# A change to a kernel

A Trainium2 kernel in raw Bass. Each change is traced through the code before it is run; then its result is given, and at the end why.

## The inputs

From the reference program:

~~~python
kernel_name = 'mk_adaln_d1_jaxref_r4_600426'
_drawn_inputs = setup_inputs
def setup_inputs(seed: int=0):
    np.random.seed(seed)
    _w = jnp.asarray
    def _L0_attn_setup():
        import jax, jax.numpy as jnp
        import numpy as np
        D_MODEL = 256
        N_HEADS = 16
        D_HEAD = 64
        B, S = (8, 256)
        EPS = 1.1920929e-07
        key = jax.random.key(seed)
        k1, k2, k3 = jax.random.split(key, 3)
        x = jax.random.normal(k1, (B, S, D_MODEL), dtype=jnp.float32)
        W_qkv = jax.random.normal(k2, (3 * N_HEADS * D_HEAD, D_MODEL), dtype=jnp.float32) * 0.02
        b_qkv = jnp.zeros((3 * N_HEADS * D_HEAD,), dtype=jnp.float32)
        W_o = jax.random.normal(k3, (D_MODEL, N_HEADS * D_HEAD), dtype=jnp.float32) * 0.02
        b_o = jnp.zeros((D_MODEL,), dtype=jnp.float32)
        return {'x': x, 'W_qkv': W_qkv, 'b_qkv': b_qkv, 'W_o': W_o, 'b_o': b_o}
    _L0_attn_in = _L0_attn_setup()
    def _L0_ffn_setup():
        import jax, jax.numpy as jnp
        import numpy as np
        B, S, D, H, E = (8, 512, 256, 1024, 16)
        key = jax.random.key(seed)
        ks = jax.random.split(key, 4)
        sd = 1.0 / np.sqrt(D).astype(np.float32)
        sh = 1.0 / np.sqrt(H).astype(np.float32)
        return {'x': jax.random.normal(ks[0], (B, S, D), jnp.float32), 'Wg': jax.random.normal(ks[1], (D, E), jnp.float32) * sd, 'bg': jnp.zeros((E,), jnp.float32), 'W1': jax.random.normal(ks[2], (E, D, H), jnp.float32) * sd, 'b1': jnp.zeros((E, H), jnp.float32), 'W2': jax.random.normal(ks[3], (E, H, D), jnp.float32) * sh, 'b2': jnp.zeros((E, D), jnp.float32)}
    _L0_ffn_in = _L0_ffn_setup()
    _L0_c = _w((lambda *s: np.random.randn(*s).astype(np.float32) * 0.05)(4, 256))
    _L0_wmod = _w((lambda *s: np.random.randn(*s).astype(np.float32) * 0.05)(256, 6 * 256) * 256 ** (-0.5))
    _d = {'L0_attn_x': _L0_attn_in['x'], 'L0_attn_W_qkv': _L0_attn_in['W_qkv'], 'L0_attn_b_qkv': _L0_attn_in['b_qkv'], 'L0_attn_W_o': _L0_attn_in['W_o'], 'L0_attn_b_o': _L0_attn_in['b_o'], 'L0_ffn_Wg': _L0_ffn_in['Wg'], 'L0_ffn_bg': _L0_ffn_in['bg'], 'L0_ffn_W1': _L0_ffn_in['W1'], 'L0_ffn_b1': _L0_ffn_in['b1'], 'L0_ffn_W2': _L0_ffn_in['W2'], 'L0_ffn_b2': _L0_ffn_in['b2'], 'L0_c': _L0_c, 'L0_wmod': _L0_wmod}
    _x0 = _d['L0_attn_x']
    _d['L0_attn_x'] = jax.random.normal(jax.random.fold_in(jax.random.key(seed), 1), (4, 1024, 256), dtype=_x0.dtype)
    del _x0
    return _d
def setup_inputs(seed=0):
    import zlib
    import numpy as np
    out = dict(_drawn_inputs(seed))
    spreads = {'L0_attn_b_qkv': (0.0, 0.333),
     'L0_attn_b_o': (0.0, 0.296),
     'L0_ffn_bg': (0.0, 0.501),
     'L0_ffn_b1': (0.0, 0.8),
     'L0_ffn_b2': (0.0, 0.8)}
    factors = {'L0_attn_W_qkv': 4.907}
    for name, (base, spread) in spreads.items():
        noise = np.random.default_rng([zlib.crc32(name.encode()), seed]).standard_normal(out[name].shape)
        drawn = base * np.exp(spread * noise) if base else spread * noise
        out[name] = jnp.asarray(drawn.astype(out[name].dtype))
    for name, factor in factors.items():
        out[name] = (out[name] * factor).astype(out[name].dtype)
    return out
~~~

## The kernel

This version passes the check below. Parts that the changes do not touch are left out, as marked.

~~~python
from contextlib import ExitStack
import concourse.bass as bass
from concourse import mybir
P = 128
B, S, D = 4, 1024, 256
H, DH = 16, 64
PAIRS = H // 2
NG = B * PAIRS
TPB = S // P
NT = B * TPB
NC = D // P
NE, HID = 16, 1024
NM = HID // P
CAP = B * S // NE
HALF = 512
LAG = PAIRS + 1
QKV = 3 * P
WROW = NC * QKV + 2
LN_EPS = 1e-5
RMS_EPS = 1.1920929e-07
BIG = 3.0e38
FAR = float(1 << 20)
ROW = 2 * D + 8
TOKEN, GATE = 2 * D, 2 * D + 1
NW = 4
HS = 8
FILL = 8
ALU = mybir.AluOpType
ACT = mybir.ActivationFunctionType
AX = mybir.AxisListType
# ... lines 31 to 33 left out
ONE = 1
SA, CA, GA, SB, CB, GB = range(6)
RISES = {
# ... lines 37 to 47 left out
    def __init__(self, seg, b, j, pp, before, since):
        self.seg, self.b, self.j, self.pp, self.before, self.since = seg, b, j, pp, before, since
        self.i = 2 * j + pp
        self.g = b * PAIRS - 1 + self.i
        self.tile = self.g - LAG
        self.att_par, self.proj_par = 1 - pp, pp
    def has(self, part):
        return part in self.seg
    def n(self, name):
        per = sum(v for k, v in RISES[name].items() if k in self.seg)
        return self.before[name] + per * self.since
    def of(self, name, k):
        return self.n(name) + k
PROJECTIONS = {0: ("q", 0), 1: ("q", 1), 2: ("k", 0), 3: ("k", 1), 4: ("v", 0), 6: ("v", 1)}
SEGS = [
# ... lines 63 to 68 left out
    (2, 0, 4, (0, 1), ("att", "proj", "ln", "post")),
    (3, 0, 4, (0, 1), ("att", "proj", "post")),
    (4, 0, 1, (0,), ("att", "post")),
    (4, 0, 1, (1,), ("post",)),
    (4, 1, 5, (0, 1), ("post",)),
]
def rises_before(k):
    done = {name: ONE for name in RISES}
    for b, j0, j1, halves, parts in SEGS[:k]:
        steps = (j1 - j0) * len(halves)
        for name, per in RISES.items():
            done[name] += steps * sum(v for part, v in per.items() if part in parts)
    return done
def run_steps(eng, body):
    for k, (b, j0, j1, halves, parts) in enumerate(SEGS):
        before = rises_before(k)
        if j1 - j0 == 1:
            for n, pp in enumerate(halves):
                body(Step(parts, b, j0, pp, before, n))
        else:
            with eng.Fori(j0, j1) as j:
                for pp in halves:
                    body(Step(parts, b, j, pp, before, 2 * (j - j0) + pp))
TOTAL = rises_before(len(SEGS))
def start_counters(eng, sems):
    for x in sems:
        eng.sem_inc(x, ONE)
def settle(eng, passed):
    eng.sem_inc(passed, 1)
def qk_count(st):
    return 8 * 16 * (st.b * PAIRS // 2 + st.j + st.pp)
def zx_count(st):
    return 32 * (st.b * PAIRS // 2 + st.j - (LAG + 1) // 2 + 1)
# ... lines 102 to 109 left out
def adaln_block(nc, x_d, wqkv_d, bv_d, wo_d, bo_d, wg_d, bg_d, w1_d, b1_d, w2_d, b2_d, c_d, wmod_d, out_d):
    keep = ExitStack()
    with keep:
        def dram(name, shape, dt=F32):
            return nc.dram_tensor(name, shape, dt, kind="Internal").ap()
        def sb(name, shape, dt=F32, stack=keep):
            return stack.enter_context(nc.sbuf_tensor(name, shape, dt))
        def sem(name):
            return keep.enter_context(nc.semaphore(name))
        mod_s = dram("mod_s", [B, 6 * D])
        z_s = dram("z_s", [NG, P, S])
        xh_s = dram("xh_s", [NT, P, 2 * D])
        slots_s = dram("slots_s", [NE * CAP, ROW])
        ident = sb("ident", [P, P])
        modB = sb("modB", [P, B, 6, D])
        logits = sb("logits", [P, NT, NE])
        slot_u = sb("slot_u", [P, NT], U32)
        gates = sb("gates", [P, NT])
        mhalf = sb("mhalf", [P, 1])
        woT = sb("woT", [P, PAIRS, D])
        boB = sb("boB", [P, D])
        wg = sb("wg", [P, NC, NE])
        bgB = sb("bgB", [P, NE])
        zt = sb("zt", [P, 2, PAIRS, P])
# ... lines 134 to 143 left out
        att = ExitStack()
        E = sb("E", [P, 2, 2, S], stack=att)
        QS = sb("QS", [P, 2, 2, S], F32R, stack=att)
        KS = sb("KS", [P, 2, 2, 2, S], F32R, stack=att)
        XQ = sb("XQ", [P, 2, S], F32R, stack=att)
        XK = sb("XK", [P, 2, S], F32R, stack=att)
        V = sb("V", [P, 2, TPB, P], stack=att)
# ... lines 151 to 155 left out
        hTh = sb("hTh", [P, 2, NC, S], F32R, stack=att)
        hTl = sb("hTl", [P, 2, NC, S], F32R, stack=att)
        W = sb("W", [P, WROW], stack=att)
# ... lines 159 to 162 left out
        zs = sb("zs", [P, S], stack=att)
        xln = sb("xln", [P, 2, D], stack=att)
# ... lines 165 to 181 left out
        sgn = zs[0:B, 0:2 * D].rearrange("p (a d) -> p a d", a=2)
        blank = KS[:, :, :, :, :].bitcast(F32).rearrange("p a b c t -> p (a b c t)")[:, 0:FILL * ROW]
        att.close()
        moe = ExitStack()
        keep.enter_context(moe)
        hs = sb("hs", [P, HS, ROW])
        W1 = sb("W1", [P, NW, NC, HID])
        W2 = sb("W2", [P, NW, NM, D])
        b1t = sb("b1t", [P, NW, NM])
        b2B = sb("b2B", [P, NW, D])
        xb = sb("xb", [P, NW, 2, ROW])
        tri = sb("tri", [P, P])
        ones = sb("ones", [P, P])
        revj = sb("revj", [P, NE])
        ebase = sb("ebase", [P, NE])
        ra = sb("ra", [P, NT, NE])
        rb = sb("rb", [P, NT, NE])
        rc = sb("rc", [P, NT, NE])
        oh = sb("oh", [P, NT, NE])
        base = sb("base", [P, NT, NE])
        r1 = sb("r1", [P, NT])
        r2 = sb("r2", [P, NT])
        r3 = sb("r3", [P, NT])
        r4 = sb("r4", [P, NT])
        keepm = sb("keepm", [P, NT])
        ext = sb("ext", [P, NT, ROW - 2 * D])
        idx = sb("idx", [P, HS], U32)
        tok = sb("tok", [P, 2, 2], U32)
        bT = sb("bT", [P, 2, NC, CAP])
        hh = sb("hh", [P, 2, NM, CAP])
        grow = sb("grow", [P, 2, D])
        yb = sb("yb", [P, 2, 2, D])
        SC = [keep.enter_context(nc.psum_tensor(f"SC{h}", [P, S], F32)) for h in range(2)]
        Z = keep.enter_context(nc.psum_tensor("Z", [P, S], F32))
        XA = keep.enter_context(nc.psum_tensor("XA", [P, HALF], F32))
        XB = keep.enter_context(nc.psum_tensor("XB", [P, HALF], F32))
# ... lines 218 to 221 left out
        exp_done = [sem(f"exp_done{h}") for h in range(2)]
        auxa_full, auxa_free = s["auxa"], sem("auxa_free")
        auxb_full, auxb_free = s["auxb"], sem("auxb_free")
# ... lines 225 to 228 left out
        z_out = sem("z_out")
        post_out = [sem(f"post_out{k}") for k in range(2)]
# ... lines 231 to 242 left out
        filled = sem("filled")
        moe_const = sem("moe_const")
        route = sem("route")
        route_exp0 = sem("route_exp0")
        route_exp = sem("route_exp")
        onehot = sem("onehot")
        prefix_mm = sem("prefix_mm")
        routed = sem("routed")
        hs_in = [sem(f"hs_in{k}") for k in range(HS)]
        idx_ok = sem("idx_ok")
        ext_ok = sem("ext_ok")
        scattered = [sem(f"scattered{k}") for k in range(HS)]
        we_in = [sem(f"we_in{k}") for k in range(NW)]
# ... lines 256 to 264 left out
        out_done = [sem(f"out_done{k}") for k in range(2)]
        sp_passed, dve_passed, pool_passed = sem("sp_passed"), sem("dve_passed"), sem("pool_passed")
        block = keep.enter_context(nc.Block())
        @block.sync
        def _(sp):
            start_counters(sp, [*post_out])
            sp.dma_start(cT[:, :], c_d).then_inc(mod_in, 16)
# ... lines 272 to 282 left out
            sp.dma_start(modB[:, :, :, :].rearrange("p b k d -> p (b k d)"),
                         mod_s.rearrange("b n -> (b n)").unsqueeze(0).broadcast_to([P, B * 6 * D])).then_inc(modb_in, 16)
            sp.wait_ge(blank_set, 2)
            for k in range(NE * CAP // P // FILL):
                sp.dma_start(slots_s[k * FILL * P:(k + 1) * FILL * P, :].rearrange("(p i) w -> p (i w)", i=FILL), blank).then_inc(filled, 16)
            def step(st):
                g = st.g
                if st.has("post"):
                    t = st.tile
                    bt = t // TPB
                    tt = t % TPB
                    sp.wait_ge(z_out, 16 * (g - 1 if st.has("att") else NG))
                    settle(sp, sp_passed)
                    sp.wait_ge(s["x1"], st.n("x1"))
                    settle(sp, sp_passed)
                    sp.dma_start(zt[:, st.pp, :, :],
                                 z_s[bass.ds(bt * PAIRS, PAIRS), :, bass.ds(tt * P, P)].rearrange("c p t -> p c t")).then_inc(zx_in[st.pp], 16)
                    sp.dma_start(xp[:, st.pp, :], x_d[t]).then_inc(zx_in[st.pp], 16)
                if st.has("proj"):
                    sp.wait_ge(s["wsplit"], st.of("wsplit", 1))
                    settle(sp, sp_passed)
                    sp.dma_start(W[:, :], wqkv_d[(st.i + 1) % PAIRS]).then_inc(w_in, 16)
                if st.has("ln"):
                    sp.wait_ge(s["xn"], st.n("xn"))
# ... lines 307 to 325 left out
                if st.has("post"):
                    sp.wait_ge(s["x1"], st.of("x1", 1))
                    settle(sp, sp_passed)
                    sp.dma_start(xh_s[t][:, D:2 * D], x1[:, st.pp, :]).then_inc(post_out[st.pp], 16)
                    sp.dma_start(out_d[t], x1[:, st.pp, :]).then_inc(post_out[st.pp], 16)
                    sp.wait_ge(s["h2"], st.of("h2", 1))
                    settle(sp, sp_passed)
                    sp.dma_start(xh_s[t][:, 0:D], h2[:, st.pp, :]).then_inc(post_out[st.pp], 16)
            run_steps(sp, step)
            sp.wait_ge(s["pv"], TOTAL["pv"])
            settle(sp, sp_passed)
            sp.wait_ge(s["zevac"], TOTAL["zevac"])
            settle(sp, sp_passed)
            sp.wait_ge(z_out, 16 * NG)
            settle(sp, sp_passed)
            def load_expert(e, pp):
                sp.dma_start(W1[:, pp, :, :], w1_d[e].rearrange("(c p) n -> p c n", p=P)).then_inc(we_in[pp], 16)
                sp.dma_start(W2[:, pp, :, :], w2_d[e].rearrange("(m p) n -> p m n", p=P)).then_inc(we_in[pp], 16)
                sp.dma_start(b1t[:, pp, :], b1_d[e]).then_inc(we_in[pp], 16)
                sp.dma_start(b2B[:, pp, :], b2_d[e].unsqueeze(0).broadcast_to([P, D])).then_inc(we_in[pp], 16)
            def load_slots(e, pp):
                sp.dma_start(xb[:, pp, :, :], slots_s[bass.ds(e * CAP, CAP), :].rearrange("(i p) d -> p i d", p=P)).then_inc(xb_in[pp], 16)
            for k in range(NW):
                load_expert(k, k)
            for k in range(2):
                sp.wait_ge(post_out[k], 48 * NT // 2 + ONE)
                settle(sp, sp_passed)
            for k in range(HS):
                sp.dma_start(hs[:, k, 0:2 * D], xh_s[k]).then_inc(hs_in[k], 16)
            with sp.Fori(1, NT // HS) as j:
                for k in range(HS):
                    sp.wait_ge(scattered[k], 16 * j)
                    settle(sp, sp_passed)
                    sp.dma_start(hs[:, k, 0:2 * D], xh_s[HS * j + k]).then_inc(hs_in[k], 16)
            for k in range(HS):
                sp.wait_ge(scattered[k], 16 * NT // HS)
            for k in range(NW):
                load_slots(k, k)
            with sp.Fori(1, NE // NW) as j:
                for k in range(NW):
                    e = NW * j + k
                    sp.wait_ge(y_mm, e - NW + 1 + ONE)
                    settle(sp, sp_passed)
                    sp.wait_ge(y_done, e - NW + 1 + ONE)
                    settle(sp, sp_passed)
                    sp.wait_ge(tok_ok, e - NW + 1)
                    settle(sp, sp_passed)
                    load_slots(e, k)
                    load_expert(e, k)
        @block.tensor
        def _(pe):
            start_counters(pe, [*scores_done, s["pv"], auxa_full, auxb_full, y_mm])
# ... lines 378 to 472 left out
                if st.has("att"):
                    weigh(TPB - 1)
            run_steps(pe, step)
            pe.wait_ge(onehot, 1)
            pe.wait_ge(moe_const, 6)
            flat = oh[:, :, :].rearrange("p t e -> p (t e)")
            pe.matmul(XA[:, :], tri[:, :], flat, start=True, stop=True)
            pe.matmul(XB[:, :], ones[:, :], flat, start=True, stop=True).then_inc(prefix_mm, 1)
            pe.wait_ge(routed, 1)
            xbT = [XA, XB]
            hid = [SC[0][:, 0:HALF], SC[0][:, HALF:S], SC[1][:, 0:HALF], SC[1][:, HALF:S]]
            yps = [Z[:, 0:HALF], Z[:, HALF:S]]
            def hidden(e, j, k):
                pe.wait_ge(we_in[k], 64 * (j + 1))
                pe.wait_ge(bT_done, e + 1)
                for m in range(4):
# ... lines 489 to 524 left out
        def _(act):
# ... lines 526 to 528 left out
            def step(st):
# ... lines 530 to 562 left out
                if st.has("att"):
                    act.wait_ge(s["pv"], st.of("pv", TPB))
                    act.wait_ge(z_out, 16 * st.g)
                    act.activation(zs[:, :], Z[:, :], ACT.Copy).then_inc(s["zevac"], 1)
                    act.wait_ge(s["zevac"], st.of("zevac", 1))
                    act.dma_start(z_s[st.g], zs[:, :]).then_inc(z_out, 16)
            run_steps(act, step)
            act.wait_ge(route_exp0, 1)
            act.activation(rb[:, :, :], ra[:, :, :], ACT.Exp).then_inc(route_exp, 1)
            hid = [SC[0][:, 0:HALF], SC[0][:, HALF:S], SC[1][:, 0:HALF], SC[1][:, HALF:S]]
            xbT = [XA, XB]
            def rows(e, k):
                act.wait_ge(xbT_mm, e + 1)
                act.activation(bT[:, k % 2, :, :], xbT[k % 2][:, :].rearrange("p (c t) -> p c t", c=NC), ACT.Copy).then_inc(bT_done, 1)
            def hidden(e, k):
                if not isinstance(e, int) or e > 1:
                    act.wait_ge(y_mm, e - 1 + ONE)
                for m in (0, 2):
                    act.wait_ge(hid_mm[m], e + 1)
                    for half in range(2):
                        last = act.activation(hh[:, k % 2, 2 * m + half, :], hid[m][:, half * CAP:(half + 1) * CAP], ACT.Relu,
                                              bias=b1t[:, k, 2 * m + half:2 * m + half + 1])
                    last.then_inc(hid_done[m], 1)
            def expert(j, k):
                e = NW * j + k
                if not isinstance(e, int) or e + 1 < NE:
                    hidden(e + 1, (k + 1) % NW)
                if not isinstance(e, int) or e + 2 < NE:
                    rows(e + 2, (k + 2) % NW)
# ... lines 592 to 596 left out
        def _(dve):
# ... lines 598 to 630 left out
                def link(ins):
                    links[0] += 1
                    ins.then_inc(s["dlink"], 1)
                    dve.wait_ge(s["dlink"], st.of("dlink", links[0]))
# ... lines 635 to 728 left out
            steps = [0]
            def link(ins):
                steps[0] += 1
                ins.then_inc(route, 1)
                dve.wait_ge(route, steps[0])
            def wide(a):
                return a.unsqueeze(2).broadcast_to([P, NT, NE])
            def each(a):
                return a.unsqueeze(1).broadcast_to([P, NT, NE])
            dve.wait_ge(auxb_free, TOTAL["auxb"])
            dve.wait_ge(moe_const, 6)
            link(dve.tensor_reduce(r1[:, :], logits[:, :, :], AX.X, ALU.max))
            dve.tensor_tensor(ra[:, :, :], logits[:, :, :], wide(r1[:, :]), ALU.subtract).then_inc(route_exp0, 1)
            dve.wait_ge(route_exp0, 1)
            link(dve.tensor_scalar(rc[:, :, :], ra[:, :, :], 0.0, None, ALU.is_ge))
            link(dve.tensor_tensor(rc[:, :, :], rc[:, :, :], each(revj[:, :]), ALU.mult))
            link(dve.tensor_reduce(r2[:, :], rc[:, :, :], AX.X, ALU.max))
            dve.tensor_tensor(oh[:, :, :], rc[:, :, :], wide(r2[:, :]), ALU.is_equal).then_inc(onehot, 1)
            dve.wait_ge(route_exp, 1)
            link(dve.tensor_reduce(r3[:, :], rb[:, :, :], AX.X, ALU.add))
            link(dve.reciprocal(r3[:, :], r3[:, :]))
            dve.wait_ge(onehot, 1)
            link(dve.tensor_tensor(rc[:, :, :], oh[:, :, :], each(ebase[:, :]), ALU.mult))
            link(dve.tensor_reduce(r4[:, :], rc[:, :, :], AX.X, ALU.add))
            dve.wait_ge(prefix_mm, 1)
            link(dve.memset(base[:, 0, :], 0.0))
            tot = XB[:, :].rearrange("p (t e) -> p t e", t=NT)
            for t in range(1, NT):
                link(dve.tensor_tensor(base[:, t, :], base[:, t - 1, :], tot[:, t - 1, :], ALU.add))
            link(dve.tensor_tensor(ra[:, :, :], XA[:, :].rearrange("p (t e) -> p t e", t=NT), base[:, :, :], ALU.add))
            link(dve.tensor_tensor(ra[:, :, :], ra[:, :, :], oh[:, :, :], ALU.mult))
            link(dve.tensor_reduce(r1[:, :], ra[:, :, :], AX.X, ALU.add))
            link(dve.tensor_scalar(keepm[:, :], r1[:, :], float(CAP), None, ALU.is_lt))
            link(dve.tensor_tensor(gates[:, :], r3[:, :], keepm[:, :], ALU.mult))
            link(dve.tensor_tensor(r1[:, :], r1[:, :], r4[:, :], ALU.add))
            link(dve.tensor_scalar(r2[:, :], keepm[:, :], -FAR, FAR, ALU.mult, ALU.add))
            link(dve.tensor_tensor(slot_u[:, :], r1[:, :], r2[:, :], ALU.add))
            for b in range(B):
                part = slice(b * TPB, (b + 1) * TPB)
                last = dve.tensor_copy(ext[:, part, 1 + b:2 + b], gates[:, part].unsqueeze(2))
                if b + 1 < B:
                    link(last)
            last.then_inc(routed, 1)
            hid = [SC[0][:, 0:HALF], SC[0][:, HALF:S], SC[1][:, 0:HALF], SC[1][:, HALF:S]]
            def hidden(e, k):
                if not isinstance(e, int) or e > 1:
                    dve.wait_ge(y_mm, e - 1 + ONE)
                for m in (1, 3):
                    dve.wait_ge(hid_mm[m], e + 1)
                    for half in range(2):
                        last = dve.tensor_scalar(hh[:, k % 2, 2 * m + half, :], hid[m][:, half * CAP:(half + 1) * CAP],
                                                 b1t[:, k, 2 * m + half:2 * m + half + 1], 0.0, ALU.add, ALU.max)
                    last.then_inc(hid_done[m], 1)
            FIN = 2 * B + 2
# ... lines 783 to 812 left out
        def _(pool):
# ... lines 814 to 829 left out
            def last_split(par):
                return pool.tensor_tensor(Wl[:, par, :], W[:, 0:NC * QKV], Wh[:, par, :].bitcast(F32), ALU.subtract)
# ... lines 832 to 834 left out
                def link(ins):
                    links[0] += 1
                    ins.then_inc(s["plink"], 1)
                    pool.wait_ge(s["plink"], st.of("plink", links[0]))
# ... lines 839 to 869 left out
            pool.wait_ge(setup_split, 1)
            last_split(0).then_inc(s["wsplit"], 1)
            run_steps(pool, step)
            pool.wait_ge(s["zevac"], TOTAL["zevac"])
            pool.wait_ge(z_out, 16 * NG)
            pool.memset(ext[:, :, :], 0.0).then_inc(moe_const, 1)
            pool.memset(ones[:, :], 1.0).then_inc(moe_const, 1)
            pool.wait_ge(moe_const, 2)
            pool.affine_select(tri[:, :], ones[:, :], pattern=[[1, P]], compare_op=ALU.is_gt, fill=0.0,
                               base=0, channel_multiplier=-1).then_inc(moe_const, 1)
            pool.iota(revj[:, :], pattern=[[-1, NE]], base=NE, channel_multiplier=0,
                      allow_small_or_imprecise_dtypes=True).then_inc(moe_const, 1)
            pool.iota(ebase[:, :], pattern=[[CAP, NE]], base=0, channel_multiplier=0,
                      allow_small_or_imprecise_dtypes=True).then_inc(moe_const, 1)
            pool.iota(ext[:, :, 0:1], pattern=[[P, NT]], base=0, channel_multiplier=1,
                      allow_small_or_imprecise_dtypes=True).then_inc(moe_const, 1)
            pool.wait_ge(routed, 1)
            def scatter(j):
                for k in range(HS):
                    if not isinstance(j, int):
                        pool.wait_ge(scattered[k], 16 * j)
                    settle(pool, pool_passed)
                    pool.tensor_copy(idx[:, k:k + 1], slot_u[:, bass.ds(HS * j + k, 1)]).then_inc(idx_ok, 1)
                    pool.tensor_copy(hs[:, k, 2 * D:ROW].unsqueeze(1), ext[:, bass.ds(HS * j + k, 1), :]).then_inc(ext_ok, 1)
                    pool.wait_ge(idx_ok, HS * j + k + 1)
                    pool.wait_ge(ext_ok, HS * j + k + 1)
                    pool.wait_ge(hs_in[k], 16 * (j + 1))
                    settle(pool, pool_passed)
                    pool.indirect_dma_start(slots_s, bass.IndirectOffsetOnAxis(idx[:, k:k + 1], 0), hs[:, k, :], None,
                                            bounds_check=NE * CAP - 1, oob_is_err=False).then_inc(scattered[k], 16)
            scatter(0)
            with pool.Fori(1, NT // HS) as j:
                scatter(j)
            out_rows = out_d.rearrange("t p d -> (t p) d")
            def expert(j, k):
                e = NW * j + k
                pool.wait_ge(xb_in[k], 16 * (j + 1))
# ... lines 907 to 919 left out
def kernel(**inputs):
# ... lines 921 to 943 left out
    for name, v in arrays.items():
        v = np.ascontiguousarray(v)
        feeds[f"in_{name}"] = v
        args.append(nc.dram_tensor(f"in_{name}", v.shape, mybir.dt.from_np(v.dtype), kind="ExternalInput").ap())
    args.append(nc.dram_tensor("out", [NT, P, D], F32, kind="ExternalOutput").ap())
# ... lines 949 to 952 left out
~~~

## The check

Each version is built for the chip and then run in the instruction-level simulator with its race detector on. The run must end, and the outputs must be finite and agree with the reference within bounds. A version can fail by a data race, a semaphore race, a deadlock, NaN or inf, wrong values, a read of memory that it has not written, or a refusal by the build. The simulator fills memory that was never written with NaN and refuses most reads of bytes that still belong to an earlier tile.

## Change 1, to the kernel above

~~~diff
--- before.py
+++ after.py
@@ -24,6 +24,10 @@
 TOKEN, GATE = 2 * D, 2 * D + 1
 NW = 4
 HS = 8
+TAIL = TPB + 1
+T0 = NT - TAIL
+GROUPS = [(0, 1)] + [(1 + 2 * k, 2) for k in range(TPB // 2)]
+LOTS = [(0, NT - TPB), (NT - TPB, NT)]
 FILL = 8
 ALU = mybir.AluOpType
 ACT = mybir.ActivationFunctionType
@@ -69,8 +73,6 @@
     (2, 0, 4, (0, 1), ("att", "proj", "ln", "post")),
     (3, 0, 4, (0, 1), ("att", "proj", "post")),
     (4, 0, 1, (0,), ("att", "post")),
-    (4, 0, 1, (1,), ("post",)),
-    (4, 1, 5, (0, 1), ("post",)),
 ]
 def rises_before(k):
     done = {name: ONE for name in RISES}
@@ -112,7 +114,13 @@
     with keep:
         def dram(name, shape, dt=F32):
             return nc.dram_tensor(name, shape, dt, kind="Internal").ap()
+        place, top = {}, [0]
         def sb(name, shape, dt=F32, stack=keep):
+            place[name] = top[0]
+            size = 4
+            for n in shape[1:]:
+                size *= n
+            top[0] += -(-size // 32) * 32
             return stack.enter_context(nc.sbuf_tensor(name, shape, dt))
         def sem(name):
             return keep.enter_context(nc.semaphore(name))
@@ -182,35 +190,46 @@
         sgn = zs[0:B, 0:2 * D].rearrange("p (a d) -> p a d", a=2)
         blank = KS[:, :, :, :, :].bitcast(F32).rearrange("p a b c t -> p (a b c t)")[:, 0:FILL * ROW]
         att.close()
-        moe = ExitStack()
-        keep.enter_context(moe)
-        hs = sb("hs", [P, HS, ROW])
+        top[0] = place["E"]
+        xb = sb("xb", [P, NW, 2, ROW])
+        hs = xb[:, :, :, :].rearrange("p a b w -> p (a b) w")
         W1 = sb("W1", [P, NW, NC, HID])
         W2 = sb("W2", [P, NW, NM, D])
         b1t = sb("b1t", [P, NW, NM])
         b2B = sb("b2B", [P, NW, D])
-        xb = sb("xb", [P, NW, 2, ROW])
+        ra = sb("ra", [P, NT, NE])
+        rb = sb("rb", [P, NT, NE])
+        rc = sb("rc", [P, NT, NE])
+        small = [sb(n, [P, NT]) for n in ("r1", "r2", "r3", "r4", "keepm")]
+        r1, r2, r3, r4, keepm = small
+        assert top[0] <= place["hTh"]
+        zA = hTh[:, :, :, :].bitcast(F32).rearrange("p a c t -> p (a c) t")
+        zB = hTl[:, :, :, :].bitcast(F32).rearrange("p a c t -> p (a c) t")
+        sb("left_below_z", [P, (place["hTh"] - top[0]) // 4])
+        hh = sb("hh", [P, 2, NM, CAP])
+        bT = sb("bT", [P, 2, NC, CAP])
+        grow = sb("grow", [P, 2, D])
+        yb = sb("yb", [P, 2, 2, D])
+        assert top[0] <= place["W"]
+        sb("left_below_w", [P, (place["W"] - top[0]) // 4])
+        th = sb("th", [P, TAIL, ROW])
+        assert top[0] <= place["zs"]
+        sb("left_zs", [P, (place["xln"] - top[0]) // 4])
         tri = sb("tri", [P, P])
         ones = sb("ones", [P, P])
         revj = sb("revj", [P, NE])
         ebase = sb("ebase", [P, NE])
-        ra = sb("ra", [P, NT, NE])
-        rb = sb("rb", [P, NT, NE])
-        rc = sb("rc", [P, NT, NE])
         oh = sb("oh", [P, NT, NE])
         base = sb("base", [P, NT, NE])
-        r1 = sb("r1", [P, NT])
-        r2 = sb("r2", [P, NT])
-        r3 = sb("r3", [P, NT])
-        r4 = sb("r4", [P, NT])
-        keepm = sb("keepm", [P, NT])
         ext = sb("ext", [P, NT, ROW - 2 * D])
         idx = sb("idx", [P, HS], U32)
         tok = sb("tok", [P, 2, 2], U32)
-        bT = sb("bT", [P, 2, NC, CAP])
-        hh = sb("hh", [P, 2, NM, CAP])
-        grow = sb("grow", [P, 2, D])
-        yb = sb("yb", [P, 2, 2, D])
+        tst = sb("tst", [P, 2, 6])
+        tmv = sb("tmv", [P, 2, 2])
+        tve = sb("tve", [P, 2])
+        trs = sb("trs", [P, 2])
+        tT = zt[:, 0, 0:2 * NC, :]
+        tp = zt[:, 0, 2 * NC:4 * NC, :].rearrange("p (q c) t -> p q (c t)", q=2)
         SC = [keep.enter_context(nc.psum_tensor(f"SC{h}", [P, S], F32)) for h in range(2)]
         Z = keep.enter_context(nc.psum_tensor("Z", [P, S], F32))
         XA = keep.enter_context(nc.psum_tensor("XA", [P, HALF], F32))
@@ -243,6 +262,19 @@
         filled = sem("filled")
         moe_const = sem("moe_const")
         route = sem("route")
+        tail_z0 = sem("tail_z0")
+        tail_z = sem("tail_z")
+        tail_x = sem("tail_x")
+        tail_wo = sem("tail_wo")
+        tail_ve = sem("tail_ve")
+        tail_rs = sem("tail_rs")
+        tail_h2 = sem("tail_h2")
+        tail_turned = sem("tail_turned")
+        tail_tT = sem("tail_tT")
+        tail_gates = sem("tail_gates")
+        tail_logged = sem("tail_logged")
+        tail_out = sem("tail_out")
+        tail_scattered = sem("tail_scattered")
         route_exp0 = sem("route_exp0")
         route_exp = sem("route_exp")
         onehot = sem("onehot")
@@ -265,6 +297,11 @@
         out_done = [sem(f"out_done{k}") for k in range(2)]
         sp_passed, dve_passed, pool_passed = sem("sp_passed"), sem("dve_passed"), sem("pool_passed")
         block = keep.enter_context(nc.Block())
+        def load_expert(eng, e, k):
+            eng.dma_start(W1[:, k, :, :], w1_d[e].rearrange("(c p) n -> p c n", p=P)).then_inc(we_in[k], 16)
+            eng.dma_start(W2[:, k, :, :], w2_d[e].rearrange("(m p) n -> p m n", p=P)).then_inc(we_in[k], 16)
+            eng.dma_start(b1t[:, k, :], b1_d[e]).then_inc(we_in[k], 16)
+            eng.dma_start(b2B[:, k, :], b2_d[e].unsqueeze(0).broadcast_to([P, D])).then_inc(we_in[k], 16)
         @block.sync
         def _(sp):
             start_counters(sp, [*post_out])
@@ -285,19 +322,35 @@
             sp.wait_ge(blank_set, 2)
             for k in range(NE * CAP // P // FILL):
                 sp.dma_start(slots_s[k * FILL * P:(k + 1) * FILL * P, :].rearrange("(p i) w -> p (i w)", i=FILL), blank).then_inc(filled, 16)
+            def load_tail(st):
+                sp.wait_ge(s["wsplit"], st.of("wsplit", 1))
+                sp.wait_ge(s["hi"], st.n("hi"))
+                sp.wait_ge(auxa_full, st.n("auxa"))
+                sp.wait_ge(auxb_full, st.n("auxb"))
+                sp.wait_ge(auxa_free, st.n("auxa"))
+                sp.wait_ge(auxb_free, st.n("auxb"))
+                b0, t0 = T0 // TPB, T0 % TPB
+                sp.dma_start(zt[:, 1, :, :], z_s[b0 * PAIRS:(b0 + 1) * PAIRS, :, t0 * P:(t0 + 1) * P].rearrange("c p t -> p c t")).then_inc(tail_z0, 16)
+                sp.dma_start(th[:, 0, D:2 * D], x_d[T0]).then_inc(tail_x, 16)
+                sp.dma_start(th[:, 1:TAIL, D:2 * D], x_d[T0 + 1:NT].rearrange("t p d -> p t d")).then_inc(tail_x, 16)
+                sp.dma_start(zA, z_s[NG - PAIRS:NG - 4].rearrange("c p t -> p c t")).then_inc(tail_z, 16)
+                sp.wait_ge(z_out, 16 * (NG - 1))
+                sp.dma_start(zB[:, 0:3, :], z_s[NG - 4:NG - 1].rearrange("c p t -> p c t")).then_inc(tail_z, 16)
             def step(st):
                 g = st.g
                 if st.has("post"):
                     t = st.tile
                     bt = t // TPB
                     tt = t % TPB
-                    sp.wait_ge(z_out, 16 * (g - 1 if st.has("att") else NG))
+                    sp.wait_ge(z_out, 16 * (g - 1))
                     settle(sp, sp_passed)
                     sp.wait_ge(s["x1"], st.n("x1"))
                     settle(sp, sp_passed)
                     sp.dma_start(zt[:, st.pp, :, :],
                                  z_s[bass.ds(bt * PAIRS, PAIRS), :, bass.ds(tt * P, P)].rearrange("c p t -> p c t")).then_inc(zx_in[st.pp], 16)
                     sp.dma_start(xp[:, st.pp, :], x_d[t]).then_inc(zx_in[st.pp], 16)
+                    if isinstance(st.b, int) and st.b == B:
+                        load_tail(st)
                 if st.has("proj"):
                     sp.wait_ge(s["wsplit"], st.of("wsplit", 1))
                     settle(sp, sp_passed)
@@ -333,32 +386,28 @@
                     sp.dma_start(xh_s[t][:, 0:D], h2[:, st.pp, :]).then_inc(post_out[st.pp], 16)
             run_steps(sp, step)
             sp.wait_ge(s["pv"], TOTAL["pv"])
-            settle(sp, sp_passed)
             sp.wait_ge(s["zevac"], TOTAL["zevac"])
-            settle(sp, sp_passed)
-            sp.wait_ge(z_out, 16 * NG)
-            settle(sp, sp_passed)
-            def load_expert(e, pp):
-                sp.dma_start(W1[:, pp, :, :], w1_d[e].rearrange("(c p) n -> p c n", p=P)).then_inc(we_in[pp], 16)
-                sp.dma_start(W2[:, pp, :, :], w2_d[e].rearrange("(m p) n -> p m n", p=P)).then_inc(we_in[pp], 16)
-                sp.dma_start(b1t[:, pp, :], b1_d[e]).then_inc(we_in[pp], 16)
-                sp.dma_start(b2B[:, pp, :], b2_d[e].unsqueeze(0).broadcast_to([P, D])).then_inc(we_in[pp], 16)
             def load_slots(e, pp):
                 sp.dma_start(xb[:, pp, :, :], slots_s[bass.ds(e * CAP, CAP), :].rearrange("(i p) d -> p i d", p=P)).then_inc(xb_in[pp], 16)
-            for k in range(NW):
-                load_expert(k, k)
             for k in range(2):
-                sp.wait_ge(post_out[k], 48 * NT // 2 + ONE)
-                settle(sp, sp_passed)
+                sp.wait_ge(post_out[k], 48 * ((T0 + 1 - k) // 2) + ONE)
             for k in range(HS):
                 sp.dma_start(hs[:, k, 0:2 * D], xh_s[k]).then_inc(hs_in[k], 16)
-            with sp.Fori(1, NT // HS) as j:
+            sp.wait_ge(tail_h2, 1)
+            sp.dma_start(xh_s[T0], th[:, 0, 0:2 * D]).then_inc(tail_out, 16)
+            sp.dma_start(out_d[T0], th[:, 0, D:2 * D]).then_inc(tail_out, 16)
+            sp.wait_ge(tail_out, 32)
+            with sp.Fori(1, LOTS[0][1] // HS) as j:
                 for k in range(HS):
                     sp.wait_ge(scattered[k], 16 * j)
                     settle(sp, sp_passed)
                     sp.dma_start(hs[:, k, 0:2 * D], xh_s[HS * j + k]).then_inc(hs_in[k], 16)
+            sp.wait_ge(tail_h2, len(GROUPS))
+            sp.dma_start(out_d[T0 + 1:NT].rearrange("t p d -> p t d"), th[:, 1:TAIL, D:2 * D]).then_inc(tail_out, 16)
             for k in range(HS):
-                sp.wait_ge(scattered[k], 16 * NT // HS)
+                sp.wait_ge(scattered[k], 16 * LOTS[0][1] // HS)
+            sp.wait_ge(tail_scattered, 16 * TPB)
+            sp.wait_ge(tail_out, 48)
             for k in range(NW):
                 load_slots(k, k)
             with sp.Fori(1, NE // NW) as j:
@@ -371,7 +420,7 @@
                     sp.wait_ge(tok_ok, e - NW + 1)
                     settle(sp, sp_passed)
                     load_slots(e, k)
-                    load_expert(e, k)
+                    load_expert(sp, e, k)
         @block.tensor
         def _(pe):
             start_counters(pe, [*scores_done, s["pv"], auxa_full, auxb_full, y_mm])
@@ -473,12 +522,61 @@
                 if st.has("att"):
                     weigh(TPB - 1)
             run_steps(pe, step)
-            pe.wait_ge(onehot, 1)
-            pe.wait_ge(moe_const, 6)
-            flat = oh[:, :, :].rearrange("p t e -> p (t e)")
-            pe.matmul(XA[:, :], tri[:, :], flat, start=True, stop=True)
-            pe.matmul(XB[:, :], ones[:, :], flat, start=True, stop=True).then_inc(prefix_mm, 1)
+            pe.wait_ge(auxa_free, TOTAL["auxa"])
+            pe.wait_ge(auxb_free, TOTAL["auxb"])
+            for h in range(2):
+                pe.wait_ge(exp_done[h], TOTAL["expd"])
+            pe.wait_ge(s["zevac"], TOTAL["zevac"])
+            def project_out(n):
+                u0, size = GROUPS[n]
+                pe.wait_ge(*((tail_z0, 16) if n == 0 else (tail_z, 32)))
+                for u in range(u0, u0 + size):
+                    bank = XA[:, 0:D] if u == 0 else SC[(u - 1) // 4][:, (u - 1) % 4 * D:((u - 1) % 4 + 1) * D]
+                    for c in range(PAIRS):
+                        if u == 0:
+                            z = zt[:, 1, c, :]
+                        else:
+                            z = [zA[:, c % 4, :], zB[:, c % 4, :]][c // 4] if c < PAIRS - 1 else zs
+                            z = z[:, (u - 1) * P:u * P]
+                        last = pe.matmul(bank, z, woT[:, c, :], start=(c == 0), stop=(c == PAIRS - 1))
+                last.then_inc(tail_wo, 1)
+            def gate_logits(n):
+                u0, size = GROUPS[n]
+                pe.wait_ge(tail_h2, n + 1)
+                for q in range(size):
+                    for c in range(NC):
+                        last = pe.transpose(Z[:, (q * NC + c) * P:(q * NC + c + 1) * P],
+                                            th[:, u0 + q, c * P:(c + 1) * P], ident[:, :])
+                last.then_inc(tail_turned, 1)
+                pe.wait_ge(tail_tT, n + 1)
+                if n > 0:
+                    pe.wait_ge(tail_logged, n)
+                for q in range(size):
+                    for c in range(NC):
+                        at = HALF + (u0 + q) * NE
+                        last = pe.matmul(Z[:, at:at + NE], tT[:, q * NC + c, :], wg[:, c, :], start=(c == 0), stop=(c == NC - 1))
+                last.then_inc(tail_gates, 1)
+            def ranks(lot):
+                t0, t1 = LOTS[lot]
+                pe.wait_ge(onehot, lot + 1)
+                pe.wait_ge(moe_const, 6)
+                flat = oh[:, t0:t1, :].rearrange("p t e -> p (t e)")
+                pe.matmul(XA[:, 0:(t1 - t0) * NE], tri[:, :], flat, start=True, stop=True)
+                pe.matmul(XB[:, 0:(t1 - t0) * NE], ones[:, :], flat, start=True, stop=True).then_inc(prefix_mm, 1)
+            project_out(0)
+            project_out(1)
+            gate_logits(0)
+            project_out(2)
+            gate_logits(1)
+            ranks(0)
+            project_out(3)
+            gate_logits(2)
+            project_out(4)
+            gate_logits(3)
+            gate_logits(4)
             pe.wait_ge(routed, 1)
+            ranks(1)
+            pe.wait_ge(routed, 2)
             xbT = [XA, XB]
             hid = [SC[0][:, 0:HALF], SC[0][:, HALF:S], SC[1][:, 0:HALF], SC[1][:, HALF:S]]
             yps = [Z[:, 0:HALF], Z[:, HALF:S]]
@@ -565,10 +663,25 @@
                     act.wait_ge(z_out, 16 * st.g)
                     act.activation(zs[:, :], Z[:, :], ACT.Copy).then_inc(s["zevac"], 1)
                     act.wait_ge(s["zevac"], st.of("zevac", 1))
-                    act.dma_start(z_s[st.g], zs[:, :]).then_inc(z_out, 16)
+                    if not (isinstance(st.b, int) and st.b == B):
+                        act.dma_start(z_s[st.g], zs[:, :]).then_inc(z_out, 16)
             run_steps(act, step)
-            act.wait_ge(route_exp0, 1)
-            act.activation(rb[:, :, :], ra[:, :, :], ACT.Exp).then_inc(route_exp, 1)
+            act.wait_ge(s["pv"], TOTAL["pv"])
+            for k in range(NW):
+                load_expert(act, k, k)
+            def turned(n):
+                act.wait_ge(tail_turned, n + 1)
+                size = GROUPS[n][1] * NC
+                act.activation(tT[:, 0:size, :], Z[:, 0:size * P].rearrange("p (c t) -> p c t", c=size), ACT.Copy).then_inc(tail_tT, 1)
+            def lot_exp(lot):
+                t0, t1 = LOTS[lot]
+                act.wait_ge(route_exp0, lot + 1)
+                act.activation(rb[:, t0:t1, :], ra[:, t0:t1, :], ACT.Exp).then_inc(route_exp, 1)
+            turned(0)
+            lot_exp(0)
+            for n in range(1, len(GROUPS)):
+                turned(n)
+            lot_exp(1)
             hid = [SC[0][:, 0:HALF], SC[0][:, HALF:S], SC[1][:, 0:HALF], SC[1][:, HALF:S]]
             xbT = [XA, XB]
             def rows(e, k):
@@ -731,44 +844,92 @@
                 steps[0] += 1
                 ins.then_inc(route, 1)
                 dve.wait_ge(route, steps[0])
-            def wide(a):
-                return a.unsqueeze(2).broadcast_to([P, NT, NE])
-            def each(a):
-                return a.unsqueeze(1).broadcast_to([P, NT, NE])
-            dve.wait_ge(auxb_free, TOTAL["auxb"])
+            def norm_tail(n):
+                u0, size = GROUPS[n]
+                tiles = slice(u0, u0 + size)
+                b = (T0 + u0) // TPB
+                def each(row):
+                    return row.unsqueeze(1).broadcast_to([P, size, D])
+                x1_, h2_, rows = th[:, tiles, D:2 * D], th[:, tiles, 0:D], tp[:, 0:size, :]
+                bank = XA[:, 0:D] if u0 == 0 else SC[(u0 - 1) // 4][:, (u0 - 1) % 4 * D:((u0 - 1) % 4 + size) * D]
+                dve.wait_ge(tail_wo, n + 1)
+                link(dve.tensor_tensor(rows, bank.rearrange("p (q d) -> p q d", q=size), each(boB[:, :]), ALU.add))
+                link(dve.tensor_tensor(rows, rows, each(modB[:, b, GA, :]), ALU.mult))
+                dve.wait_ge(tail_x, 32)
+                link(dve.tensor_tensor(x1_, rows, x1_, ALU.add))
+                for q in range(size):
+                    link(dve.bn_stats(tst[:, q, :], th[:, u0 + q, D:2 * D]))
+                for q in range(size):
+                    link(dve.bn_aggr(tmv[:, q, :], tst[:, q, :]))
+                dve.tensor_scalar(tve[:, 0:size], tmv[:, 0:size, 1], LN_EPS, None, ALU.add).then_inc(tail_ve, 1)
+                dve.wait_ge(tail_rs, n + 1)
+                for q in range(size):
+                    link(dve.tensor_scalar(th[:, u0 + q, 0:D], th[:, u0 + q, D:2 * D], tmv[:, q, 0:1], trs[:, q:q + 1],
+                                           ALU.subtract, ALU.mult))
+                link(dve.tensor_tensor(h2_, h2_, each(modB[:, b, CB, :]), ALU.mult))
+                dve.tensor_tensor(h2_, h2_, each(modB[:, b, SB, :]), ALU.add).then_inc(tail_h2, 1)
+            def tail_logits(n):
+                u0, size = GROUPS[n]
+                dve.wait_ge(tail_gates, n + 1)
+                at = HALF + u0 * NE
+                dve.tensor_tensor(logits[:, T0 + u0:T0 + u0 + size, :],
+                                  Z[:, at:at + size * NE].rearrange("p (q e) -> p q e", q=size),
+                                  bgB[:, :].unsqueeze(1).broadcast_to([P, size, NE]), ALU.add).then_inc(tail_logged, 1)
+            def route_lot(lot):
+                t0, t1 = LOTS[lot]
+                tiles, count = slice(t0, t1), t1 - t0
+                def wide(a):
+                    return a[:, tiles].unsqueeze(2).broadcast_to([P, count, NE])
+                def each(a):
+                    return a.unsqueeze(1).broadcast_to([P, count, NE])
+                ra_, rb_, rc_, oh_ = (x[:, tiles, :] for x in (ra, rb, rc, oh))
+                link(dve.tensor_reduce(r1[:, tiles], logits[:, tiles, :], AX.X, ALU.max))
+                dve.tensor_tensor(ra_, logits[:, tiles, :], wide(r1), ALU.subtract).then_inc(route_exp0, 1)
+                dve.wait_ge(route_exp0, lot + 1)
+                link(dve.tensor_scalar(rc_, ra_, 0.0, None, ALU.is_ge))
+                link(dve.tensor_tensor(rc_, rc_, each(revj[:, :]), ALU.mult))
+                link(dve.tensor_reduce(r2[:, tiles], rc_, AX.X, ALU.max))
+                dve.tensor_tensor(oh_, rc_, wide(r2), ALU.is_equal).then_inc(onehot, 1)
+                dve.wait_ge(route_exp, lot + 1)
+                link(dve.tensor_reduce(r3[:, tiles], rb_, AX.X, ALU.add))
+                link(dve.reciprocal(r3[:, tiles], r3[:, tiles]))
+                dve.wait_ge(onehot, lot + 1)
+                link(dve.tensor_tensor(rc_, oh_, each(ebase[:, :]), ALU.mult))
+                link(dve.tensor_reduce(r4[:, tiles], rc_, AX.X, ALU.add))
+                if t0 == 0:
+                    link(dve.memset(base[:, 0, :], 0.0))
+                dve.wait_ge(prefix_mm, lot + 1)
+                tot = XB[:, 0:count * NE].rearrange("p (t e) -> p t e", t=count)
+                for t in range(t0 + 1, min(t1 + 1, NT)):
+                    link(dve.tensor_tensor(base[:, t, :], base[:, t - 1, :], tot[:, t - 1 - t0, :], ALU.add))
+                link(dve.tensor_tensor(ra_, XA[:, 0:count * NE].rearrange("p (t e) -> p t e", t=count), base[:, tiles, :], ALU.add))
+                link(dve.tensor_tensor(ra_, ra_, oh_, ALU.mult))
+                link(dve.tensor_reduce(r1[:, tiles], ra_, AX.X, ALU.add))
+                link(dve.tensor_scalar(keepm[:, tiles], r1[:, tiles], float(CAP), None, ALU.is_lt))
+                link(dve.tensor_tensor(gates[:, tiles], r3[:, tiles], keepm[:, tiles], ALU.mult))
+                link(dve.tensor_tensor(r1[:, tiles], r1[:, tiles], r4[:, tiles], ALU.add))
+                link(dve.tensor_scalar(r2[:, tiles], keepm[:, tiles], -FAR, FAR, ALU.mult, ALU.add))
+                link(dve.tensor_tensor(slot_u[:, tiles], r1[:, tiles], r2[:, tiles], ALU.add))
+                for b in range(t0 // TPB, t1 // TPB):
+                    part = slice(b * TPB, (b + 1) * TPB)
+                    last = dve.tensor_copy(ext[:, part, 1 + b:2 + b], gates[:, part].unsqueeze(2))
+                    if b + 1 < t1 // TPB or lot == 1:
+                        link(last)
+                if lot == 1:
+                    last = dve.tensor_copy(th[:, 1:TAIL, 2 * D:ROW], ext[:, tiles, :])
+                last.then_inc(routed, 1)
+            norm_tail(0)
+            norm_tail(1)
             dve.wait_ge(moe_const, 6)
-            link(dve.tensor_reduce(r1[:, :], logits[:, :, :], AX.X, ALU.max))
-            dve.tensor_tensor(ra[:, :, :], logits[:, :, :], wide(r1[:, :]), ALU.subtract).then_inc(route_exp0, 1)
-            dve.wait_ge(route_exp0, 1)
-            link(dve.tensor_scalar(rc[:, :, :], ra[:, :, :], 0.0, None, ALU.is_ge))
-            link(dve.tensor_tensor(rc[:, :, :], rc[:, :, :], each(revj[:, :]), ALU.mult))
-            link(dve.tensor_reduce(r2[:, :], rc[:, :, :], AX.X, ALU.max))
-            dve.tensor_tensor(oh[:, :, :], rc[:, :, :], wide(r2[:, :]), ALU.is_equal).then_inc(onehot, 1)
-            dve.wait_ge(route_exp, 1)
-            link(dve.tensor_reduce(r3[:, :], rb[:, :, :], AX.X, ALU.add))
-            link(dve.reciprocal(r3[:, :], r3[:, :]))
-            dve.wait_ge(onehot, 1)
-            link(dve.tensor_tensor(rc[:, :, :], oh[:, :, :], each(ebase[:, :]), ALU.mult))
-            link(dve.tensor_reduce(r4[:, :], rc[:, :, :], AX.X, ALU.add))
-            dve.wait_ge(prefix_mm, 1)
-            link(dve.memset(base[:, 0, :], 0.0))
-            tot = XB[:, :].rearrange("p (t e) -> p t e", t=NT)
-            for t in range(1, NT):
-                link(dve.tensor_tensor(base[:, t, :], base[:, t - 1, :], tot[:, t - 1, :], ALU.add))
-            link(dve.tensor_tensor(ra[:, :, :], XA[:, :].rearrange("p (t e) -> p t e", t=NT), base[:, :, :], ALU.add))
-            link(dve.tensor_tensor(ra[:, :, :], ra[:, :, :], oh[:, :, :], ALU.mult))
-            link(dve.tensor_reduce(r1[:, :], ra[:, :, :], AX.X, ALU.add))
-            link(dve.tensor_scalar(keepm[:, :], r1[:, :], float(CAP), None, ALU.is_lt))
-            link(dve.tensor_tensor(gates[:, :], r3[:, :], keepm[:, :], ALU.mult))
-            link(dve.tensor_tensor(r1[:, :], r1[:, :], r4[:, :], ALU.add))
-            link(dve.tensor_scalar(r2[:, :], keepm[:, :], -FAR, FAR, ALU.mult, ALU.add))
-            link(dve.tensor_tensor(slot_u[:, :], r1[:, :], r2[:, :], ALU.add))
-            for b in range(B):
-                part = slice(b * TPB, (b + 1) * TPB)
-                last = dve.tensor_copy(ext[:, part, 1 + b:2 + b], gates[:, part].unsqueeze(2))
-                if b + 1 < B:
-                    link(last)
-            last.then_inc(routed, 1)
+            tail_logits(0)
+            dve.wait_ge(tail_logged, 1)
+            route_lot(0)
+            for n in range(2, len(GROUPS)):
+                norm_tail(n)
+                tail_logits(n - 1)
+            tail_logits(len(GROUPS) - 1)
+            dve.wait_ge(tail_logged, len(GROUPS))
+            route_lot(1)
             hid = [SC[0][:, 0:HALF], SC[0][:, HALF:S], SC[1][:, 0:HALF], SC[1][:, HALF:S]]
             def hidden(e, k):
                 if not isinstance(e, int) or e > 1:
@@ -870,8 +1031,6 @@
             pool.wait_ge(setup_split, 1)
             last_split(0).then_inc(s["wsplit"], 1)
             run_steps(pool, step)
-            pool.wait_ge(s["zevac"], TOTAL["zevac"])
-            pool.wait_ge(z_out, 16 * NG)
             pool.memset(ext[:, :, :], 0.0).then_inc(moe_const, 1)
             pool.memset(ones[:, :], 1.0).then_inc(moe_const, 1)
             pool.wait_ge(moe_const, 2)
@@ -883,23 +1042,36 @@
                       allow_small_or_imprecise_dtypes=True).then_inc(moe_const, 1)
             pool.iota(ext[:, :, 0:1], pattern=[[P, NT]], base=0, channel_multiplier=1,
                       allow_small_or_imprecise_dtypes=True).then_inc(moe_const, 1)
+            def tail_pow(n, size=2):
+                pool.wait_ge(tail_ve, n + 1)
+                pool.tensor_tensor(trs[:, 0:size], tve[:, 0:size], mhalf[:, :].broadcast_to([P, size]), ALU.pow).then_inc(tail_rs, 1)
+            tail_pow(0, 1)
+            tail_pow(1)
             pool.wait_ge(routed, 1)
             def scatter(j):
-                for k in range(HS):
-                    if not isinstance(j, int):
-                        pool.wait_ge(scattered[k], 16 * j)
-                    settle(pool, pool_passed)
-                    pool.tensor_copy(idx[:, k:k + 1], slot_u[:, bass.ds(HS * j + k, 1)]).then_inc(idx_ok, 1)
-                    pool.tensor_copy(hs[:, k, 2 * D:ROW].unsqueeze(1), ext[:, bass.ds(HS * j + k, 1), :]).then_inc(ext_ok, 1)
-                    pool.wait_ge(idx_ok, HS * j + k + 1)
-                    pool.wait_ge(ext_ok, HS * j + k + 1)
-                    pool.wait_ge(hs_in[k], 16 * (j + 1))
-                    settle(pool, pool_passed)
-                    pool.indirect_dma_start(slots_s, bass.IndirectOffsetOnAxis(idx[:, k:k + 1], 0), hs[:, k, :], None,
-                                            bounds_check=NE * CAP - 1, oob_is_err=False).then_inc(scattered[k], 16)
+                for ks in (range(HS // 2), range(HS // 2, HS)):
+                    for k in ks:
+                        if not isinstance(j, int):
+                            pool.wait_ge(scattered[k], 16 * j)
+                        settle(pool, pool_passed)
+                        pool.tensor_copy(idx[:, k:k + 1], slot_u[:, bass.ds(HS * j + k, 1)]).then_inc(idx_ok, 1)
+                        pool.tensor_copy(hs[:, k, 2 * D:ROW].unsqueeze(1), ext[:, bass.ds(HS * j + k, 1), :]).then_inc(ext_ok, 1)
+                    for k in ks:
+                        pool.wait_ge(idx_ok, HS * j + k + 1)
+                        pool.wait_ge(ext_ok, HS * j + k + 1)
+                        pool.wait_ge(hs_in[k], 16 * (j + 1))
+                        settle(pool, pool_passed)
+                        pool.indirect_dma_start(slots_s, bass.IndirectOffsetOnAxis(idx[:, k:k + 1], 0), hs[:, k, :], None,
+                                                bounds_check=NE * CAP - 1, oob_is_err=False).then_inc(scattered[k], 16)
+            tail_pow(2)
             scatter(0)
-            with pool.Fori(1, NT // HS) as j:
+            with pool.Fori(1, LOTS[0][1] // HS) as j:
+                tail_pow(j + 2)
                 scatter(j)
+            pool.wait_ge(routed, 2)
+            for k in range(TPB):
+                pool.indirect_dma_start(slots_s, bass.IndirectOffsetOnAxis(slot_u[:, NT - TPB + k:NT - TPB + k + 1], 0), th[:, 1 + k, :], None,
+                                        bounds_check=NE * CAP - 1, oob_is_err=False).then_inc(tail_scattered, 16)
             out_rows = out_d.rearrange("t p d -> (t p) d")
             def expert(j, k):
                 e = NW * j + k
~~~

### Trace

1. Hunks in order:
 - Constants: `TAIL` = 9, `T0` = 23, `GROUPS` = (0,1),(1,2),(3,2),(5,2),(7,2), `LOTS` = (0,24),(24,32).
 - `SEGS` loses the two post-only segments.
 - `sb` records byte places. The late SBUF area is re-laid: `hs` becomes a view of `xb`, `hh`..`yb` go over hTh/hTl, `th` over `W`, and the routing tables from `xln` on.
 - Thirteen `tail_*` semaphores are added, and `load_expert` becomes shared.
 - sp gains `load_tail` and new counts.
 - PE gains `project_out`, `gate_logits`, `ranks`.
 - act issues the first expert loads, then `turned` and `lot_exp`, and skips the last z store.
 - DVE gains `norm_tail`, `tail_logits`, `route_lot`.
 - Pool loses two waits, gains `tail_pow`, a regrouped scatter and eight scatters from `th`.

2. Which tiles stay in the steps? At b=4, j=0, pp=0, g = 31 and the tile is 22. Tiles 0..22 are stepped, and `T0` = 23 begins the tail. The tail covers 23 (batch 2) and 24..31 (batch 3), and `b = (T0 + u0) // TPB` gives 2, then 3. Tile parity equals pp, so 12 even and 11 odd tiles have 48 each. `48 * ((T0 + 1 - k) // 2) + ONE` gives 12 and 11, and the counts agree.

3. Layout below hTh: `xb` 16640, W1 32768, W2 32768, b1t 128, b2B 4096, ra/rb/rc 6144, small 640, total 93184 bytes. The printed buffers E, QS, KS, XQ, XK, V total 90112, plus left-out lines 151-155. Whether the first assert holds depends on those lines. `hh`, `bT`, `grow`, `yb` take 26624 of the 32768 in hTh and hTl. `th` takes 18720 from `W`, with left-out lines 159-162 inside that span. No printed line makes an assert false.

4. Can act's expert loads land on live attention bytes? They cover QS, KS, XQ, XK and part of V. `act.wait_ge(s["pv"], TOTAL["pv"])` precedes them; scores precede weighing on PE, and the Trainium skill's TensorE page says matmuls start and complete in program order. sp's `hs` loads over E wait for the same total. Later reloads of `we_in` slots come from sp behind `y_mm` and `y_done`, so the two issuers are ordered.

5. `load_tail` writes hTh, hTl, W's area and `zt[:, 1]`. hT's last readers are projections, and `auxa_full` and `auxb_full` at `st.n` cover them. `st.of("wsplit", 1)` includes the pool's extra split of the setup, hence the last split too. For `zt[:, 1]`, the step has waited `s["x1"]` at `st.n`, so tile 21 is finished. The order holds as far as the printed lines reach.

6. z values: the step waits z_out 16*30 = 480. Stores are serialised by act's own `16 * st.g` wait, so z 0..29 are in DRAM. Tile 23 reads 16..23, and zA reads 24..27. After 496, zB reads 28..30. Pair 31 is never stored; PE reads it from `zs` after zevac TOTAL. For c=4..6 the index is zB 0..2, and slot 3 is never read. `left_zs` leaves zs untouched, so no unwritten byte is consumed.

7. PSUM: u=0 uses XA. Groups 1..4 each take one 2 KiB bank of SC, and the two tiles of a group accumulate one after the other, so a second `start` breaks no open sum. SC is freed by `exp_done`, Z by zevac, XA and XB by their free counts. Transposes take Z bank 0 and gates Z bank 1 at columns 512+16u, up to 656. The next transpose follows `tail_tT`, and the next gate matmul follows `tail_logged`. XA's first `ranks` write waits `onehot`, after norm_tail(0) on DVE. `ranks(1)` waits `routed` 1, after DVE has consumed lot 0. No bank has two engines at once.

8. Deadlock? PE's gate_logits(0) needs `tail_h2` 1, from DVE and tail_pow(0). Pool issues moe_const and both first pows before waiting `routed`. gate_logits(1) needs act's turned(1), behind lot_exp(0), behind route_lot(0) up to `route_exp0`, which needs gates 1 only. PE then serves ranks(0), and `routed` reaches 1. tail_pow(2) follows; tail_pow(3) and (4) run at j=1 and 2, each behind a scatter needing `hs_in`. sp supplies these: it has waited only `tail_h2` 1 and `tail_out` 32, and tile 23's row is in DRAM before `xh_s[23]` is loaded at j=2. gate_logits(3) needs norm_tail(3), behind tail_logits(1); gate_logits(4) needs norm_tail(4), behind tail_logits(2). Every wait has an earlier supplier.

9. Small tail buffers: `tp` and `tT` lie in `zt[:, 0]`, whose last reader is tile 22's projection. DVE writes after `tail_wo`, act after `tail_turned`, both later on PE. `tT` is rewritten only after the next transposes, behind the matmuls that read it. tve's rewrite follows `tail_rs`, and trs's rewrite follows the next `tail_ve`, issued after linked reads. tail_x is waited at its full 32, tail_z at 32, tail_out at 32 then 48, tail_scattered at 128.

10. DVE's `auxb_free` wait is gone; are logits 0..22 landed before route_lot(0)? PE waits `auxb_free` TOTAL before project_out(0), whose `tail_wo` DVE waits for, so the order is transitive. base[24] is written in lot 0 by `min(t1 + 1, NT)` from tot row 23; lot 1 starts at 25. ext columns 1..3 are filled in lot 0 and column 4 in lot 1, with the copy into `th` linked behind it.

11. Pool: removing zevac and z_out leaves `ext`, `ones`, `tri` over `xln` and about 4 KiB after it. xln's readers are earlier, and tile 22's pow presumably orders Pool behind DVE and PE. What lies beyond xln is left out (lines 165-181). A late reader there, such as a store of h2 or a softmax sum, would race, but no printed line places one there.

12. Scatter groups of four: idx_ok and ext_ok rise on one FIFO engine, the waits rise with them, and idx slots are distinct. Rewrites wait `scattered`. `load_slots` over the shared `hs` waits 48 per slot, all of lot 0. The tail scatters take slot_u columns after `routed` 2; row order h2 then x1 matches xh_s.

13. Forecast: a pass. The riskiest access is the load into hTh/hTl and `th` during the last step, closed by `load_tail`'s waits on wsplit, `hi`, `auxa_full`, `auxb_full`, `auxa_free` and `auxb_free`. The residual risk is a race or a failed assert in the unprinted allocations.

Verdict before the run: it passes the check (chance of passing: 70 in 100).

### Result

The version passed the check.

## Why change 1 passed

A near version failed with a data race:

~~~text
PsumBankConflict: PSUM bank conflict (core 0): DVE READ(Z) and the earlier PE WRITE(Z) both use PSUM bank 5, partitions 0-31, and nothing orders them: the earlier instruction is PE instruction #5056 and engine DVE is only synchronized with PE instructions through #5048.
Prior Instruction I-4108 :  PE Matmult out=[dt.float32@Z_set+608:[[1024, 128], [1, 16]]] in=[dt.float32@wg_set+16:[[32, 128], [1, 16]], dt.float32@zt_set+384:[[2048, 128], [1, 128]]] start_tensor_calc=False stop_tensor_calc=True tile_size=(128, 128) tile_position=(0, 0)  update:S[tail_gates]++1
[cut]
~~~

From that version to this one:

~~~diff
--- before.py
+++ after.py
@@ -273,4 +273,5 @@
         tail_tT = sem("tail_tT")
         tail_gates = sem("tail_gates")
+        tail_logged = sem("tail_logged")
         tail_out = sem("tail_out")
         tail_scattered = sem("tail_scattered")
@@ -549,4 +550,6 @@
                 last.then_inc(tail_turned, 1)
                 pe.wait_ge(tail_tT, n + 1)
+                if n > 0:
+                    pe.wait_ge(tail_logged, n)
                 for q in range(size):
                     for c in range(NC):
@@ -870,7 +873,7 @@
                 dve.wait_ge(tail_gates, n + 1)
                 at = HALF + u0 * NE
-                link(dve.tensor_tensor(logits[:, T0 + u0:T0 + u0 + size, :],
-                                       Z[:, at:at + size * NE].rearrange("p (q e) -> p q e", q=size),
-                                       bgB[:, :].unsqueeze(1).broadcast_to([P, size, NE]), ALU.add))
+                dve.tensor_tensor(logits[:, T0 + u0:T0 + u0 + size, :],
+                                  Z[:, at:at + size * NE].rearrange("p (q e) -> p q e", q=size),
+                                  bgB[:, :].unsqueeze(1).broadcast_to([P, size, NE]), ALU.add).then_inc(tail_logged, 1)
             def route_lot(lot):
                 t0, t1 = LOTS[lot]
@@ -920,9 +923,11 @@
             dve.wait_ge(moe_const, 6)
             tail_logits(0)
+            dve.wait_ge(tail_logged, 1)
             route_lot(0)
             for n in range(2, len(GROUPS)):
                 norm_tail(n)
-            for n in range(1, len(GROUPS)):
-                tail_logits(n)
+                tail_logits(n - 1)
+            tail_logits(len(GROUPS) - 1)
+            dve.wait_ge(tail_logged, len(GROUPS))
             route_lot(1)
             hid = [SC[0][:, 0:HALF], SC[0][:, HALF:S], SC[1][:, 0:HALF], SC[1][:, HALF:S]]
~~~

The weakest place is Z's second bank. Every group's gate logits land there, at `HALF + (u0 + q) * NE`, so without a wait back from DVE, PE may write the next group's columns while DVE reads the previous ones.

The message's `Z_set+608` is 512 + 6*16: tile 6, the last matmul of `gate_logits(3)`. `#5048` lies eight PE instructions earlier: four transposes and four matmuls, so it is the last of `project_out(4)`. That version's DVE ran `norm_tail(2)` to `norm_tail(4)` first. The racing read is therefore likely `tail_logits(1)` or `tail_logits(2)`, since only `tail_gates` 4 would cover #5056. Different columns did not help.

The deciding rule is in the message and on the Trainium skill's PSUM page: two engines on one bank and quadrant must be ordered, whatever the address.

Now `pe.wait_ge(tail_logged, n)` holds PE until DVE has finished reading the earlier groups. DVE's order had to change too: with the wait alone, `norm_tail(4)` would need `project_out(4)`, queued behind `gate_logits(2)`, whose wait needs `tail_logits(1)`, queued behind `norm_tail(4)`: a deadlock (not run). `tail_logits(n - 1)` inside the loop avoids it.

On a chip. No chip run of this version is shown, and a pass in the simulator leaves that open.

The trace in hindsight. The forecast was right. Step 7 decided it with "the next gate matmul follows `tail_logged`", and step 8 traced the waits without finding a cycle.

One false phrase, in step 1: "the routing tables from `xln` on". `ra`, `rb`, `rc` and the `small` tables lie below `hTh`, as step 3's own sum has them; `tri` to `ext` do start at `xln`.

Step 13 named the `load_tail` writes as riskiest; the near version shows the gate bank was at least as exposed.

Steps 3, 5 and 11 rested partly on left-out lines, and step 11's "presumably" was a guess. The result settles for the simulator that the placement asserts hold and that no flagged race lies beyond `xln`.

To carry over. When a change lets one engine write new columns of a PSUM bank while another still reads older columns, look for a wait back from the reader, then check that both engines' program orders can satisfy it without a cycle.
